# A change to a kernel

A Trainium2 kernel in raw Bass. Each change is traced through the code before it is run; then its result is given, and at the end why.

## The inputs

From the reference program:

~~~python
kernel_name = 'mk_prb_d1_jaxref_r8_6d0ed6'
~~~

The reference program's inputs, by name, type and shape:

~~~text
L0_attn_data: float32 [2, 1024, 512]
L0_attn_weight: float32 [512, 512]
L0_attn_mask: int32 [512, 512]
L0_ffn_w_gate: float32 [1376, 512]
L0_ffn_w_up: float32 [1376, 512]
L0_ffn_w_down: float32 [512, 1376]
L0_ffn_mlp_output_scale: float32 [512]
L0_ffn_lr_A: float32 [512, 64]
L0_ffn_lr_B: float32 [64, 512]
L0_ffn_up_reorder_index: int32 [512]
L0_ffn_down_reorder_index: int32 [1376]
~~~

## The kernel

This version passes the check below. Parts that the changes do not touch are left out, as marked.

~~~python
from contextlib import ExitStack
import concourse.bass as bass
from concourse import mybir
F32 = mybir.dt.float32
F16 = mybir.dt.float16
I32 = mybir.dt.int32
U32 = mybir.dt.uint32
ALU = mybir.AluOpType
ACT = mybir.ActivationFunctionType
AX = mybir.AxisListType
RMAX = bass.bass_isa.ReduceOp.max
P = 128
BLOCK = 16
SELECT = 128
MASK_BLOCK = 32
EPS = 1e-5
TOP = 448.0
LEVEL = 6.0
TINY = 1e-12
XS = 256.0
EXPONENT = 0x7F800000
HALF_BIT = 0x00400000
STEP = 2.0 ** 22
FLOOR = 1.5 * STEP
W1_TOP = 1024.0
LOW_CLIP = TINY * LEVEL
HIGH_CLIP = TOP * LEVEL
def blocks(ap):
    return ap.rearrange("p (b j) -> p b j", j=BLOCK)
def positive(n):
    return not isinstance(n, int) or n > 0
def spread(ap, nb):
    return ap.unsqueeze(2).broadcast_to([P, nb, BLOCK])
def ffn_kernel(nc, x, w_attn, mask, w_gate, w_up, w_down, out_scale, lr_a, lr_b, up_index, down_index, out,
               wdt_dram, acc_dram):
    bsz, q_len, D = x.shape
    T = bsz * q_len
    F = w_gate.shape[0]
    R = lr_a.shape[1]
    NT = T // P
    KT = D // P
    FT = -(-F // P)
    FL = F - (FT - 1) * P
    FP = FT * P
    NW = 2 * FT
    QX = D - SELECT
    QH = F - SELECT
    NBX = QX // BLOCK
    NBH = QH // BLOCK
    NBF = F // BLOCK
    CH = [(c, min(512, F - c)) for c in range(0, F, 512)]
    CT = [-(-n // P) for _, n in CH]
    CJ = [2 * sum(CT[:c]) for c in range(3)]
    TILES = [(m, sum(CT[:c]) + f) for c in range(3) for m in range(2) for f in range(CT[c])]
    GROUPS = [(g, min(4, FT - g)) for g in range(0, FT, 4)]
    NA = NT // 2
    assert NT == 16 and D == 512 and CT == [4, 4, 3] and len(GROUPS) == 3
    x_rows = x.rearrange("a s d -> (a s) d")
    out_rows = out.rearrange("a s d -> (a s) d").rearrange("(t p) d -> t p d", p=P)
    with ExitStack() as ctx:
        def sb(name, shape, dt):
            return ctx.enter_context(nc.sbuf_tensor(name, shape, dt))
        def sem(name):
            return ctx.enter_context(nc.semaphore(name))
        RH = sb("RH", [P, NT * F], F32)
        RW = sb("RW", [P, KT * NW * P], F32)
        RX = sb("RX", [P, NT * D], F32)
        RD = sb("RD", [P, FT * D], F32)
        hc = [RH[:, NT * at:NT * (at + n)].rearrange("p (t f) -> p t f", t=NT) for at, n in CH]
        x_raw = RH[:, 0:NT * D].rearrange("p (t d) -> p t d", t=NT)
        w_raw = RH[:, NT * D:(NT + NW) * D].rearrange("p (j d) -> p j d", j=NW)
        spare = [RH[:, (NT + NW + n) * D:(NT + NW + n + 1) * D] for n in range(4)]
        ws = spare[0:2]
        wth = [a.bitcast(F16).rearrange("p (s d) -> p s d", s=2) for a in spare[2:4]]
        assert (NT + NW + 4) * D <= NT * F
        side = RH[:, NT * D:NT * D + 3 * D]
        wq = [RW[:, D * CJ[c]:D * (CJ[c] + 2 * CT[c])].bitcast(F16).rearrange("p (s k n) -> p s k n", s=2, k=KT)
              for c in range(3)]
        at = 0
        def scratch(n):
            nonlocal at
            at += n
            return RW[:, at - n:at]
# ... lines 84 to 92 left out
        msum = scratch(2 * KT * D // MASK_BLOCK).rearrange("p (s b) -> p s b", s=2)
        assert at <= D * CJ[2]
        at = D * CJ[2]
        w1 = scratch(KT * D).bitcast(F16).rearrange("p (s k n) -> p s k n", s=2, k=KT)
        xs = [scratch(D) for _ in range(2)]
        assert at <= KT * NW * P
        at = 0
        ba, bz, bq = [None] * 2, [None] * 2, [None] * 2
        for p in range(2):
            ba[p], bz[p] = scratch(FP), scratch(FP)
            if p == 0:
                bq[p] = scratch(FP)
        assert at <= D * CJ[2]
        at = D * CJ[2]
        bq[1] = scratch(FP)
        xt = RX[:, :].bitcast(F16).rearrange("p (t s d) -> p t s d", t=NT, s=2)
# ... lines 109 to 119 left out
        qz = [sb(f"qz{p}", [P, QX], F32) for p in range(2)] + [side[:, D:D + QX]]
        qd = [sb(f"qd{p}", [P, D], F32) for p in range(2)] + [side[:, 2 * D:3 * D]]
        small = [sb(f"small{p}", [P, 3, NBH if p < 2 else NBX], F32) for p in range(3)]
        hb = sb("hb", [P, NT, NBF], F32)
        ones32 = hb[:, :, :].rearrange("p t b -> p (t b)")[:, 0:P]
        mv = sb("mv", [P, NT, 2], F32)
        rs = sb("rs", [P, 4, NT], F32)
        amx = sb("amx", [P, NT], F32)
        wmx = sb("wmx", [P, NW], F32)
        winv = sb("winv", [P, NW], F32)
        osc = sb("osc", [P, KT], F32)
        osn = sb("osn", [P, KT], F32)
        kd = sb("kd", [P, 2, KT], F32)
        sc = sb("sc", [P, 56], F32)
        ps = ctx.enter_context(nc.psum_tensor("ps", [P, 8, 512], F32))
        flat = ps[:, :, :].rearrange("p b n -> p (b n)")
        names = iter(range(56))
        def scalar():
            n = next(names)
            return sc[:, n:n + 1]
# ... lines 140 to 161 left out
        s_wdg = sem("w_down_gathered")
        s_xsc, s_wsc, s_dsc, s_hsc = (sem(f"{n}_scale_ready") for n in ("x", "gate_up", "down", "h"))
        w_rows, w_T1, w_h1, w_l1 = sem("w_rows"), sem("w_turned"), sem("w_split_high"), sem("w_split_low")
        a_mm, a_acc, a_st = sem("attn_product"), sem("attn_added"), sem("attn_stored")
# ... lines 166 to 170 left out
        class Quant:
            def __init__(self, n):
                self.P = sem(f"{n}_source_ready")
                self.bmax, self.t, self.iq = (sem(f"{n}_{s}") for s in ("bmax", "clipped", "inverse"))
                self.a, self.z, self.r = (sem(f"{n}_{s}") for s in ("scaled", "exponent", "magic"))
                self.w, self.q, self.dq = (sem(f"{n}_{s}") for s in ("shifted", "level", "dequantised"))
                self.kept, self.T = sem(f"{n}_kept"), sem(f"{n}_turned_back")
                self.hi, self.lo = sem(f"{n}_high"), sem(f"{n}_low")
        QW, QT, QD, QB = Quant("w"), Quant("x"), Quant("d"), Quant("h")
# ... lines 180 to 185 left out
        def tile_of(ap, t):
            return ap[:, bass.ds(t, 1), :].rearrange("p a d -> p (a d)")
        def xhalf(t, s):
            return xt[:, bass.ds(t, 1), s, :].rearrange("p a d -> p (a d)")
        def wqtile(c, j, s):
            return wq[c][:, s, :, bass.ds((j - CJ[c]) * P, P)]
        def four(ap):
            return ap.rearrange("p (k n) -> p k n", n=P)
        @block.sync
        def _(sp):
# ... lines 196 to 214 left out
            for f in range(FT):
                n = P if f < FT - 1 else FL
                sp.wait_ge(s_wdc, f + 1)
                sp.dma_start(wdt_dram[f * P:f * P + n, :], qd[f % 2][0:n, :]).then_inc(s_wds[f % 2], 16)
            with sp.Fori(0, NT) as t:
                sp.wait_ge(a_acc, t + 1)
# ... lines 221 to 223 left out
            def load(t, p):
                sp.dma_start(accb[p], acc_dram[bass.ds(t, 1)].rearrange("a p d -> p (a d)")).then_inc(b_ld[p], 16)
            def store(t, p):
                sp.wait_ge(b_out, t + 1)
                sp.dma_start(out_rows[bass.ds(t, 1)].rearrange("a p d -> p (a d)"), outb[p]).then_inc(b_st[p], 16)
# ... lines 229 to 271 left out
        def turn(dst, src):
            return nc.tensor.transpose(dst, src, ident[:, :])
        def turn4(dst, src):
            for k in range(KT):
                m = turn(dst[:, k * P:(k + 1) * P], src[:, k * P:(k + 1) * P])
            return m
        def three(dst, lh, ll, rh, rl, first, last):
            nc.tensor.matmul(dst, lh, rh, start=first, stop=False)
            nc.tensor.matmul(dst, lh, rl, start=False, stop=False)
            return nc.tensor.matmul(dst, ll, rh, start=False, stop=last)
        def xcol(t, s, k):
            return xt[:, bass.ds(t, 1), s, k * P:(k + 1) * P].rearrange("p a d -> p (a d)")
        @block.tensor
        def _(pe):
            pe.wait_ge(s_pool, 8)
            def norm_T(t, p):
                pe.wait_ge(n_xs, t + 1)
                if positive(t - 1):
                    pe.wait_ge(n_lo, t - 1)
                turn4(ps[:, 5 + p, :], xs[p]).then_inc(n_xT, 1)
# ... lines 292 to 315 left out
            for f in range(FT):
                n = P if f < FT - 1 else FL
                if f < 2:
                    pe.wait_ge(s_abc, 3 + f)
                else:
                    pe.wait_ge(s_wdc, f - 1)
                for c in range(KT):
                    m = turn(ps[0:n, 5 + f % 2, c * P:(c + 1) * P], wd_raw[:, c, f * P:f * P + n])
                m.then_inc(s_wdT, 1)
            def attn(t, p):
                if positive(t - 1):
                    pe.wait_ge(a_acc, t - 1)
                for k in range(KT):
                    m = three(ps[:, 3 + p, :], xcol(t, 0, k), xcol(t, 1, k), w1[:, 0, k, :], w1[:, 1, k, :],
                              k == 0, k == KT - 1)
                m.then_inc(a_mm, 1)
            def w_turn(j, p, bank):
                pe.wait_ge(w_rows, j + 1)
                if positive(j):
                    pe.wait_ge(w_l1, j)
                turn4(ps[:, bank, :], ws[p]).then_inc(w_T1, 1)
            def w_permute(j, p, bank):
                pe.wait_ge(w_l1, j + 1)
                for s in range(2):
                    for k in range(KT):
                        m = nc.tensor.matmul(ps[:, bank, :], wth[p][:, s, k * P:(k + 1) * P], onehot[:, k, :],
                                             start=(s + k == 0), stop=(s == 1 and k == KT - 1))
                m.then_inc(QW.P, 1)
            def turn_back(Z, j, src, bank):
                pe.wait_ge(Z.dq, j + 1)
                pe.wait_ge(Z.kept, j + 1)
                if positive(j):
                    pe.wait_ge(Z.lo, j)
                turn4(ps[:, bank, :], src).then_inc(Z.T, 1)
            def x_permute(t):
                if positive(t):
                    pe.wait_ge(QT.a, t)
                    pe.wait_ge(QT.kept, t)
                for s in range(2):
                    for k in range(KT):
                        m = nc.tensor.matmul(ps[:, 0, :], xcol(t, s, k), onehot[:, k, :],
                                             start=(s + k == 0), stop=(s == 1 and k == KT - 1))
                m.then_inc(QT.P, 1)
            def gate_up(c, t, p):
                n = CH[c][1]
                u = NT * c + t
                bank = (2, 2, 0)[c] + 2 * p
                if positive(u - 1):
                    pe.wait_ge(h_mul, u - 1)
                if c == 0:
                    pe.wait_ge(QT.lo, t + 1)
                for m in range(2):
                    cols = slice(m * CT[c] * P, m * CT[c] * P + n)
                    for k in range(KT):
                        last = three(ps[:, bank + m, 0:n], xcol(t, 0, k), xcol(t, 1, k),
                                     wq[c][:, 0, k, cols], wq[c][:, 1, k, cols], k == 0, k == KT - 1)
                last.then_inc(h_mm, 1)
            pe.wait_ge(s_w1f, KT)
            pe.wait_ge(s_w1l, 1)
            attn(0, 0)
            attn(1, 1)
            with pe.Fori(0, NA // 2 - 1) as i:
                attn(2 * i + 2, 0)
                attn(2 * i + 3, 1)
            J0 = CJ[1]
            w_turn(0, 0, 2)
            pe.wait_ge(s_onehot, KT)
            w_permute(0, 0, 0)
            w_turn(1, 1, 2)
            pe.wait_ge(s_abc, KT)
            w_permute(1, 1, 7)
            w_turn(2, 0, 2)
            for j in range(J0):
                if j + 2 < J0:
                    pe.wait_ge(QW.kept, j + 1)
                    pe.wait_ge(QW.a, j + 1)
                    w_permute(j + 2, j % 2, (0, 7)[j % 2])
                turn_back(QW, j, qd[j % 2], 1)
                if j + 3 < J0:
                    w_turn(j + 3, (j + 3) % 2, 2)
                attn(NA + j, j % 2)
            pe.wait_ge(QW.a, J0)
            pe.wait_ge(QW.kept, J0)
            w_turn(J0, 0, 7)
            x_permute(0)
            pe.wait_ge(QW.lo, J0)
            turn_back(QT, 0, qd[0], 1)
            x_permute(1)
            pe.wait_ge(a_acc, NT)
            pe.wait_ge(w_l1, J0)
            pe.wait_ge(s_wdc, FT)
            def pair0(i, last=False, more=True):
                t = 2 * i
                j = i + J0
                turn_back(QT, t + 1, qd[1], 1)
                if not last:
                    x_permute(t + 2)
                w_permute(j, 0, 7)
                gate_up(0, t, 0)
                if not last:
                    turn_back(QT, t + 2, qd[0], 1)
                    x_permute(t + 3)
                turn_back(QW, j, qd[2], 6)
                pe.wait_ge(QW.a, j + 1)
                w_turn(j + 1, 0, 7)
                gate_up(0, t + 1, 1)
            pair0(0)
            with pe.Fori(1, NT // 2 - 1) as i:
                pair0(i)
            pair0(NT // 2 - 1, last=True)
            J1 = CJ[2]
            def pair1(i, w=True, more=True):
                t = 2 * i
                j = i + J1
                if w:
                    w_permute(j, 0, 7)
                gate_up(1, t, 0)
                if w:
                    turn_back(QW, j, qd[0], 6)
                    if more:
                        w_turn(j + 1, 0, 7)
                gate_up(1, t + 1, 1)
            pe.wait_ge(QW.lo, J1)
            with pe.Fori(0, NW - J1 - 1) as i:
                pair1(i)
            pair1(NW - J1 - 1, more=False)
            with pe.Fori(NW - J1, NT // 2) as i:
                pair1(i, w=False)
            pe.wait_ge(s_wdg, 16 * FT)
            pe.wait_ge(QW.lo, NW)
            pe.wait_ge(QT.lo, NT)
            def turn_groups(Z, src, t, bank):
                for g, (f0, nf) in enumerate(GROUPS):
                    for f in range(f0, f0 + nf):
                        m = turn(ps[:, bank + g, (f - f0) * P:(f - f0 + 1) * P], src[:, f * P:(f + 1) * P])
                    m.then_inc(Z.T, 1)
            for c in range(KT):
                if c:
                    pe.wait_ge(QD.lo, 3 * c)
                if c == 0:
                    pe.wait_ge(h_mul, 2 * NT)
                for f in range(FT):
                    m = turn(flat[:, 5 * 512 + f * P:5 * 512 + (f + 1) * P], wd_rows[:, f, c, :])
                m.then_inc(QD.P, 1)
                for q in range(3):
                    gate_up(2, 4 * c + q, q % 2)
                pe.wait_ge(QD.dq, c + 1)
                pe.wait_ge(QD.kept, c + 1)
                turn_groups(QD, bq[0], c, 5)
                gate_up(2, 4 * c + 3, 1)
            def down(t, p):
                pe.wait_ge(QB.lo, 3 * t + 3)
                if positive(t - 1):
                    pe.wait_ge(b_out, t - 1)
                for f in range(FT):
                    cols = slice(f * P, (f + 1) * P)
                    m = three(ps[:, p, :].rearrange("p (c d) -> p c d", c=KT), ht[:, p, 0, cols], ht[:, p, 1, cols],
                              wd[:, f, :, 0, :], wd[:, f, :, 1, :], f == 0, f == FT - 1)
                m.then_inc(b_mm, 1)
            def b_turn(t, p):
                pe.wait_ge(QB.dq, t + 1)
                pe.wait_ge(QB.kept, t + 1)
                turn_groups(QB, bq[p], t, 2 + 3 * p)
            pe.wait_ge(h_mul, 3 * NT)
            pe.wait_ge(QD.lo, 3 * KT)
            b_turn(0, 0)
            b_turn(1, 1)
            down(0, 0)
            with pe.Fori(1, NT // 2) as i:
                b_turn(2 * i, 0)
                down(2 * i - 1, 1)
                b_turn(2 * i + 1, 1)
                down(2 * i, 0)
            down(NT - 1, 1)
        class Tile:
            def __init__(self, v, Z, t, src, nb, lo, hi, k, a, z, dq, sm, bmax=None):
                self.v, self.Z, self.t, self.src, self.nb = v, Z, t, src, nb
                self.lo, self.hi, self.k, self.a, self.z, self.dq, self.sm = lo, hi, k, a, z, dq, sm
                self.n = nb * BLOCK
                self.bmax = sm[:, 0, 0:nb] if bmax is None else bmax
            def maxima(self):
                self.v.wait_ge(self.Z.P, self.t + 1)
                nc.vector.tensor_reduce(self.bmax, blocks(self.src), AX.X, ALU.max,
                                        apply_absolute_value=True).then_inc(self.Z.bmax, 1)
            def clip(self, wait=True):
                if wait:
                    self.v.wait_ge(self.Z.bmax, self.t + 1)
                nc.vector.tensor_scalar(self.sm[:, 1, 0:self.nb], self.bmax, self.lo, self.hi,
                                        ALU.max, ALU.min).then_inc(self.Z.t, 1)
            def inverse(self):
                self.v.wait_ge(self.Z.t, self.t + 1)
                nc.vector.reciprocal(self.sm[:, 2, 0:self.nb], self.sm[:, 1, 0:self.nb]).then_inc(self.Z.iq, 1)
            def scaled(self):
                self.v.wait_ge(self.Z.iq, self.t + 1)
                parts = self.src if isinstance(self.src, list) else [self.src]
                at = 0
                for s in parts:
                    n = s.shape[-1]
                    b = at // BLOCK
                    m = nc.vector.scalar_tensor_tensor(
                        out=blocks(self.a[:, at:at + n]), in0=blocks(s), scalar=LEVEL,
                        in1=spread(self.sm[:, 2, b:b + n // BLOCK], n // BLOCK), op0=ALU.mult, op1=ALU.mult)
                    at += n
                m.then_inc(self.Z.a, 1)
            def exponent(self):
                self.v.wait_ge(self.Z.a, self.t + 1)
                nc.vector.tensor_scalar(self.z[:, 0:self.n].bitcast(I32), self.a[:, 0:self.n].bitcast(I32),
                                        EXPONENT, HALF_BIT, ALU.bitwise_and, ALU.bitwise_or).then_inc(self.Z.z, 1)
            def shifted(self):
                self.v.wait_ge(self.Z.r, self.t + 1)
                n = self.n
                nc.vector.scalar_tensor_tensor(out=self.a[:, 0:n], in0=self.z[:, 0:n], scalar=FLOOR,
                                               in1=self.a[:, 0:n], op0=ALU.add, op1=ALU.add).then_inc(self.Z.w, 1)
            def level(self):
                self.v.wait_ge(self.Z.w, self.t + 1)
                n = self.n
                nc.vector.scalar_tensor_tensor(out=self.a[:, 0:n], in0=self.z[:, 0:n], scalar=FLOOR,
                                               in1=self.a[:, 0:n], op0=ALU.add, op1=ALU.subtract,
                                               reverse1=True).then_inc(self.Z.q, 1)
            def dequantised(self):
                self.v.wait_ge(self.Z.q, self.t + 1)
                n = self.n
                nc.vector.scalar_tensor_tensor(out=blocks(self.dq[:, 0:n]), in0=blocks(self.a[:, 0:n]), scalar=self.k,
                                               in1=spread(self.sm[:, 1, 0:self.nb], self.nb), op0=ALU.mult,
                                               op1=ALU.mult).then_inc(self.Z.dq, 1)
            def head(self):
                self.maxima()
                self.clip()
                self.inverse()
                self.scaled()
                self.exponent()
            def tail(self):
                self.shifted()
                self.level()
                self.dequantised()
        def magic(act, Z, t, n, z):
            act.wait_ge(Z.z, t + 1)
            nc.scalar.activation(z[:, 0:n], z[:, 0:n], ACT.Relu, bias=nfloor, scale=STEP).then_inc(Z.r, 1)
        @block.vector
        def _(v):
            V = nc.vector
            steps = [0]
            def link(ins):
                steps[0] += 1
                ins.then_inc(s_dc, 1)
                v.wait_ge(s_dc, steps[0])
            V.memset(nfloor, -FLOOR).then_inc(s_norm, 1)
            for t in range(NT):
                if t % (NT // 4) == 0:
                    v.wait_ge(s_xl[t // (NT // 4)], 16)
                last = V.bn_stats(bst[:, t, :], x_raw[:, t, :])
            link(last)
            for t in range(NT):
                last = V.bn_aggr(mv[:, t, :], bst[:, t, :])
            link(last)
            link(V.tensor_scalar(rs[:, 0, :], mv[:, :, 1], EPS, None, ALU.add))
            V.tensor_copy(rs[:, 1, :], rs[:, 0, :]).then_inc(s_var, 1)
# ... lines 573 to 580 left out
            def norm_max(t, p):
                v.wait_ge(n_xs, t + 1)
                V.tensor_reduce(amx[:, bass.ds(t, 1)], xs[p], AX.X, ALU.max, apply_absolute_value=True).then_inc(n_mx, 1)
            def norm_low(t, p):
                v.wait_ge(n_hi, t + 1)
                V.scalar_tensor_tensor(out=xhalf(t, 1), in0=ps[:, 5 + p, :], scalar=XS, in1=xhalf(t, 0),
                                       op0=ALU.mult, op1=ALU.subtract).then_inc(n_lo, 1)
# ... lines 588 to 638 left out
            def acc(t, p):
                v.wait_ge(a_mm, t + 1)
                V.scalar_tensor_tensor(out=tile_of(x_raw, t), in0=ps[:, 3 + p, :], scalar=w1s, in1=tile_of(x_raw, t),
                                       op0=ALU.mult, op1=ALU.add).then_inc(a_acc, 1)
            v.wait_ge(s_wl, 16 * NW)
            v.wait_ge(s_w1s, 1)
            def w_max(j):
                return V.tensor_reduce(wmx[:, bass.ds(j, 1)], tile_of(w_raw, j), AX.X, ALU.max, apply_absolute_value=True)
            per = NW // (NA - 1)
            for j in range(NW - per * (NA - 1)):
                w_max(per * (NA - 1) + j)
            with v.Fori(0, (NA - 2) // 2) as i:
# ... lines 651 to 654 left out
            for q in range(per):
                last = w_max(per * (NA - 2) + q)
            link(last)
            for n, m, dst in ((3, 0, awg), (4, 1, awu)):
                cols = [(CJ[c] + m * CT[c], CT[c]) for c in range(3)]
                for c, (j0, w) in enumerate(cols):
                    last = V.tensor_reduce(rs[:, m, c:c + 1], wmx[:, j0:j0 + w], AX.X, ALU.max)
                link(last)
                V.tensor_reduce(dst, rs[:, m, 0:3], AX.X, ALU.max).then_inc(s_amax[n], 1)
            acc(NA - 2, 0)
# ... lines 665 to 672 left out
            for c in range(3):
                for m, s in enumerate((tmp, tmp2)):
                    j0 = CJ[c] + m * CT[c]
                    V.tensor_copy(winv[:, j0:j0 + CT[c]], s.broadcast_to([P, CT[c]])).then_inc(s_wsc, 1)
            V.tensor_tensor(xg, sx, swg, ALU.mult).then_inc(s_xsc, 1)
# ... lines 678 to 690 left out
            def low1(j, p, bank):
                v.wait_ge(w_h1, j + 1)
                V.tensor_tensor(wth[p][:, 1, :], ps[:, bank, :], wth[p][:, 0, :], ALU.subtract).then_inc(w_l1, 1)
            def low2(c, j, bank):
                v.wait_ge(QW.hi, j + 1)
                V.tensor_tensor(wqtile(c, j, 1), four(ps[:, bank, :]), wqtile(c, j, 0), ALU.subtract).then_inc(QW.lo, 1)
            def w_tile(j, b, bank):
                return Tile(v, QW, j, ps[:, bank, 0:QX], NBX, LOW_CLIP, HIGH_CLIP, 1.0 / LEVEL, qa[b], qz[b], qd[b],
                            small[b])
            for p in range(2):
                v.wait_ge(s_wds[p], 16 * ((FT + 1 - p) // 2))
            J0 = CJ[1]
            low1(0, 0, 2)
            low1(1, 1, 2)
            w_tile(0, 0, 0).head()
            for j in range(J0):
                now = w_tile(j, j % 2, (0, 7)[j % 2])
                new = w_tile(j + 1, 1 - j % 2, (7, 0)[j % 2]) if j + 1 < J0 else None
                if new:
                    new.maxima()
                now.shifted()
                if new:
                    new.clip()
                now.level()
                if new:
                    new.inverse()
                if j >= 2:
                    v.wait_ge(QW.T, j - 1)
                now.dequantised()
                if j >= 1:
                    low2(0, j - 1, 1)
                if new:
                    new.scaled()
                if j + 2 < J0:
                    low1(j + 2, j % 2, 2)
                if new:
                    new.exponent()
                if j >= 1:
                    acc(NA + j - 1, (j - 1) % 2)
            low1(J0, 0, 7)
            low2(0, J0 - 1, 1)
            acc(NT - 1, 1)
            v.wait_ge(s_xsc, 6)
            v.wait_ge(a_st, 16 * NT)
            def x_tile(t, p):
                return Tile(v, QT, t, ps[:, 0, 0:QX], NBX, lox, hix, k6x, qa[p], qz[p], qd[p], small[p])
            def x_tail(t, p):
                if isinstance(t, int) and t < 2:
                    v.wait_ge(QW.T, J0)
                else:
                    v.wait_ge(QT.T, t - 1)
                x_tile(t, p).tail()
            def x_low(t):
                v.wait_ge(QT.hi, t + 1)
                V.tensor_tensor(xhalf(t, 1), ps[:, 1, :], xhalf(t, 0), ALU.subtract).then_inc(QT.lo, 1)
            def h_mult(c, t, p):
                n = CH[c][1]
                u = NT * c + t
                v.wait_ge(h_silu, u + 1)
                V.scalar_tensor_tensor(out=tile_of(hc[c], t), in0=ps[:, (3, 3, 1)[c] + 2 * p, 0:n], scalar=xu,
                                       in1=tile_of(hc[c], t), op0=ALU.mult, op1=ALU.mult).then_inc(h_mul, 1)
            def h_max(c, t):
                at, n = CH[c]
                v.wait_ge(h_mul, NT * c + t + 1)
                V.tensor_reduce(hb[:, bass.ds(t, 1), at // BLOCK:(at + n) // BLOCK].rearrange("p a b -> p (a b)"),
                                blocks(tile_of(hc[c], t)), AX.X, ALU.max, apply_absolute_value=True).then_inc(h_red, 1)
            def x_half(t, p, done, ahead):
                if ahead > 0:
                    x_low(t + 1)
                if ahead > 1:
                    x_tile(t + 2, p).head()
                if done:
                    h_mult(0, t - 1, 1 - p)
                if ahead > 1:
                    x_tail(t + 2, p)
                if done:
                    h_max(0, t - 1)
            def pair0(i, first=False, last=False):
                t = 2 * i
                j = i + J0
                x_half(t, 0, not first, 1 if last else 2)
                w_tile(j, 2, 7).head()
                x_half(t + 1, 1, True, 0 if last else 2)
                if positive(j - J0):
                    v.wait_ge(QW.T, j)
                w_tile(j, 2, 7).tail()
                low1(j + 1, 0, 7)
                low2(1, j, 6)
            x_tile(0, 0).head()
            x_tail(0, 0)
            x_low(0)
            x_tile(1, 1).head()
            x_tail(1, 1)
            pair0(0, first=True)
            with v.Fori(1, NT // 2 - 1) as i:
                pair0(i)
            pair0(NT // 2 - 1, last=True)
            h_mult(0, NT - 1, 1)
            h_max(0, NT - 1)
            J1 = CJ[2]
            def pair1(i, first=False, w=True, more=True):
                t = 2 * i
                j = i + J1
                if not first:
                    h_mult(1, t - 1, 1)
                if w:
                    w_tile(j, 0, 7).head()
                if not first:
                    h_max(1, t - 1)
                if w:
                    if not first:
                        v.wait_ge(QW.T, j)
                    w_tile(j, 0, 7).tail()
                h_mult(1, t, 0)
                if w and more:
                    low1(j + 1, 0, 7)
                h_max(1, t)
                if w:
                    low2(2, j, 6)
            v.wait_ge(QT.T, NT)
            pair1(0, first=True)
            with v.Fori(1, NW - J1 - 1) as i:
                pair1(i)
            pair1(NW - J1 - 1, more=False)
            with v.Fori(NW - J1, NT // 2) as i:
                pair1(i, w=False)
            h_mult(1, NT - 1, 1)
            for b in bq[0:1]:
                V.memset(b[:, F:FP], 0.0).then_inc(s_zero, 1)
            h_max(1, NT - 1)
            v.wait_ge(s_dsc, 5)
            def lows(Z, t, bank, dst):
                for g, (f0, nf) in enumerate(GROUPS):
                    v.wait_ge(Z.hi, 3 * t + g + 1)
                    hi, lo = dst(f0, nf)
                    V.tensor_tensor(lo, four(ps[:, bank + g, 0:nf * P]), hi, ALU.subtract).then_inc(Z.lo, 1)
            def h_done(t, p):
                h_mult(2, t, p)
                h_max(2, t)
            for c in range(KT):
                d = Tile(v, QD, c, flat[:, 5 * 512:5 * 512 + QH], NBH, lod, hid, kd[:, 1, c:c + 1], ba[0], bz[0], bq[0],
                         small[0])
                d.head()
                h_done(4 * c, 0)
                if c:
                    v.wait_ge(QD.T, 3 * c)
                d.tail()
                h_done(4 * c + 1, 1)
                h_done(4 * c + 2, 0)
                lows(QD, c, 5, lambda f0, nf: (wd[:, f0:f0 + nf, c, 0, :], wd[:, f0:f0 + nf, c, 1, :]))
                h_done(4 * c + 3, 1)
            v.wait_ge(h_red, 3 * NT)
            V.tensor_reduce(ah, hb[:, :, :].rearrange("p t b -> p (t b)"), AX.X, ALU.max).then_inc(s_amax[6], 1)
            V.memset(bq[1][:, F:FP], 0.0).then_inc(s_zero, 1)
            v.wait_ge(s_gmax[6], 1)
            link(V.tensor_scalar(sh, gh, 1.0 / top, TINY, ALU.mult, ALU.max))
            link(V.reciprocal(k1h, sh))
            V.tensor_scalar(loh, sh, LOW_CLIP, None, ALU.mult).then_inc(s_hsc, 1)
            V.tensor_scalar(hih, sh, HIGH_CLIP, None, ALU.mult).then_inc(s_hsc, 1)
            V.tensor_scalar(k6h, k1h, 1.0 / LEVEL, None, ALU.mult).then_inc(s_hsc, 1)
            V.tensor_tensor(sdh, sh, sdo, ALU.mult).then_inc(s_hsc, 1)
            v.wait_ge(s_hsc, 4)
            def b_tile(t, p):
                parts = [tile_of(hc[c], t)[:, 0:min(n, QH - at)] for c, (at, n) in enumerate(CH)]
                return Tile(v, QB, t, parts, NBH, loh, hih, k6h, ba[p], bz[p], bq[p], small[p],
                            bmax=hb[:, bass.ds(t, 1), 0:NBH].rearrange("p a b -> p (a b)"))
            def b_low(t, p, g):
                f0, nf = GROUPS[g]
                v.wait_ge(QB.hi, 3 * t + g + 1)
                hi, lo = (four(ht[:, p, s, f0 * P:(f0 + nf) * P]) for s in range(2))
                V.tensor_tensor(lo, four(ps[:, 2 + 3 * p + g, 0:nf * P]), hi, ALU.subtract).then_inc(QB.lo, 1)
            def result(p, i):
                v.wait_ge(b_mm, 2 * i + p + 1)
                v.wait_ge(b_ld[p], 16 * (i + 1))
                if positive(i):
                    v.wait_ge(b_st[p], 16 * i)
                V.scalar_tensor_tensor(out=outb[p], in0=ps[:, p, :], scalar=sdh, in1=accb[p],
                                       op0=ALU.mult, op1=ALU.add).then_inc(b_out, 1)
            def b_step(t, p, lows=True, res=None, last=False):
                now, new = b_tile(t, p), None if last else b_tile(t + 1, 1 - p)
                now.shifted()
                if new:
                    new.clip(wait=False)
                now.level()
                if new:
                    new.inverse()
                if positive(t - 1):
                    v.wait_ge(QB.T, 3 * (t - 1))
                now.dequantised()
# ... lines 880 to 885 left out
                if lows:
                    b_low(t - 1, 1 - p, 1)
                    b_low(t - 1, 1 - p, 2)
                if res is not None:
                    result(p, res)
            first = b_tile(0, 0)
            first.clip(wait=False)
            first.inverse()
            first.scaled()
            first.exponent()
            b_step(0, 0, lows=False)
            b_step(1, 1)
            with v.Fori(1, NT // 2 - 1) as i:
                b_step(2 * i, 0, res=i - 1)
                b_step(2 * i + 1, 1, res=i - 1)
            b_step(NT - 2, 0, res=NT // 2 - 2)
            b_step(NT - 1, 1, res=NT // 2 - 2, last=True)
            for g in range(3):
                b_low(NT - 1, 1, g)
# ... lines 905 to 907 left out
        def _(act):
            A = nc.scalar
            act.wait_ge(s_var, 1)
            A.activation(rs[:, 1, :], rs[:, 1, :], ACT.Sqrt).then_inc(s_sqrt, 1)
            def norm(t, p):
                if positive(t - 1):
                    act.wait_ge(n_xT, t - 1)
                    act.wait_ge(n_mx, t - 1)
                A.activation(xs[p], tile_of(x_raw, t), ACT.Identity, scale=rs[:, 2, bass.ds(t, 1)],
                             bias=rs[:, 3, bass.ds(t, 1)]).then_inc(n_xs, 1)
            def norm_high(t, p):
                act.wait_ge(n_xT, t + 1)
                A.activation(xhalf(t, 0), ps[:, 5 + p, :], ACT.Copy, scale=XS).then_inc(n_hi, 1)
# ... lines 921 to 937 left out
            def wd_copy(f):
                n = P if f < FT - 1 else FL
                act.wait_ge(s_wdT, f + 1)
                if f >= 2:
                    act.wait_ge(s_wds[f % 2], 16 * (f // 2))
                A.activation(qd[f % 2][0:n, :], ps[0:n, 5 + f % 2, :], ACT.Copy).then_inc(s_wdc, 1)
            wd_copy(0)
            wd_copy(1)
# ... lines 946 to 948 left out
            for f in range(2, FT):
                wd_copy(f)
            act.wait_ge(s_wsc, 6)
            for p in range(2):
                act.wait_ge(s_wds[p], 16 * ((FT + 1 - p) // 2))
            def rows(j, p, single=False):
                if positive(j - 1):
                    act.wait_ge(w_T1, j if single else j - 1)
                A.activation(ws[p], tile_of(w_raw, j), ACT.Copy, scale=winv[:, bass.ds(j, 1)]).then_inc(w_rows, 1)
            def high1(j, p, bank, single=False):
                act.wait_ge(w_T1, j + 1)
                if positive(j - 1):
                    act.wait_ge(QW.P, j if single else j - 1)
                A.activation(wth[p][:, 0, :], ps[:, bank, :], ACT.Copy).then_inc(w_h1, 1)
            def high2(c, j, bank):
                act.wait_ge(QW.T, j + 1)
                A.activation(wqtile(c, j, 0), four(ps[:, bank, :]), ACT.Copy).then_inc(QW.hi, 1)
            def kept(Z, t, dst, bank, scale, free, n):
                act.wait_ge(Z.a, t + 1)
                if positive(n):
                    act.wait_ge(free, n)
                A.activation(dst[:, QX:D], ps[:, bank, QX:D], ACT.Copy, scale=scale).then_inc(Z.kept, 1)
            J0 = CJ[1]
            rows(0, 0)
            rows(1, 1)
            high1(0, 0, 2)
            rows(2, 0)
            high1(1, 1, 2)
            kept(QW, 0, qd[0], 0, 1.0, None, 0)
            magic(act, QW, 0, QX, qz[0])
            for j in range(J0):
                if j + 3 < J0:
                    rows(j + 3, (j + 3) % 2)
                if j + 2 < J0:
                    if j == 0:
                        act.wait_ge(s_w1l, 1)
                    high1(j + 2, j % 2, 2)
                if j >= 1:
                    high2(0, j - 1, 1)
                if j + 1 < J0:
                    p = 1 - j % 2
                    kept(QW, j + 1, qd[p], (0, 7)[p], 1.0, QW.T, j)
                    magic(act, QW, j + 1, QX, qz[p])
            rows(J0, 0, single=True)
            high1(J0, 0, 7, single=True)
            high2(0, J0 - 1, 1)
            act.wait_ge(s_xsc, 6)
            act.wait_ge(a_st, 16 * NT)
            def x_kept(t, p):
                first = isinstance(t, int) and t < 2
                kept(QT, t, qd[p], 0, k1x, QW.T if first else QT.T, J0 if first else t - 1)
            def x_high(t):
                act.wait_ge(QT.T, t + 1)
                A.activation(xhalf(t, 0), ps[:, 1, :], ACT.Copy).then_inc(QT.hi, 1)
            def silu(c, t, p):
                n = CH[c][1]
                act.wait_ge(h_mm, NT * c + t + 1)
                A.activation(tile_of(hc[c], t), ps[:, (2, 2, 0)[c] + 2 * p, 0:n], ACT.Silu, scale=xg).then_inc(h_silu, 1)
            x_kept(0, 0)
            magic(act, QT, 0, QX, qz[0])
            x_high(0)
            x_kept(1, 1)
            magic(act, QT, 1, QX, qz[1])
            def x_half(t, p, done, ahead):
                if ahead > 0:
                    x_high(t + 1)
                if ahead > 1:
                    x_kept(t + 2, p)
                    magic(act, QT, t + 2, QX, qz[p])
                if done:
                    silu(0, t - 1, 1 - p)
            def w_kept(j, dst):
                kept(QW, j, dst, 7, 1.0, QW.T, j)
            def pair0(i, first=False, last=False):
                t = 2 * i
                j = i + J0
                x_half(t, 0, not first, 1 if last else 2)
                rows(j + 1, 0, single=True)
                w_kept(j, qd[2])
                magic(act, QW, j, QX, qz[2])
                x_half(t + 1, 1, True, 0 if last else 2)
                high1(j + 1, 0, 7, single=True)
                high2(1, j, 6)
            pair0(0, first=True)
            with act.Fori(1, NT // 2 - 1) as i:
                pair0(i)
            pair0(NT // 2 - 1, last=True)
            silu(0, NT - 1, 1)
            J1 = CJ[2]
            def pair1(i, first=False, w=True, more=True):
                t = 2 * i
                j = i + J1
                if not first:
                    silu(1, t - 1, 1)
                if w:
                    w_kept(j, qd[0])
                    magic(act, QW, j, QX, qz[0])
                    if more:
                        rows(j + 1, 0, single=True)
                silu(1, t, 0)
                if w:
                    if more:
                        high1(j + 1, 0, 7, single=True)
                    high2(2, j, 6)
            act.wait_ge(QT.T, NT)
            pair1(0, first=True)
            with act.Fori(1, NW - J1 - 1) as i:
                pair1(i)
            pair1(NW - J1 - 1, more=False)
            with act.Fori(NW - J1, NT // 2) as i:
                pair1(i, w=False)
            silu(1, NT - 1, 1)
            act.wait_ge(s_dsc, 5)
            for c in range(KT):
                act.wait_ge(QD.a, c + 1)
                if c:
                    act.wait_ge(QD.T, 3 * c)
                A.activation(bq[0][:, QH:F], flat[:, 5 * 512 + QH:5 * 512 + F], ACT.Copy,
                             scale=kd[:, 0, c:c + 1]).then_inc(QD.kept, 1)
                magic(act, QD, c, QH, bz[0])
                for q in range(3):
                    silu(2, 4 * c + q, q % 2)
                for g, (f0, nf) in enumerate(GROUPS):
                    act.wait_ge(QD.T, 3 * c + g + 1)
                    A.activation(wd[:, f0:f0 + nf, c, 0, :], four(ps[:, 5 + g, 0:nf * P]), ACT.Copy).then_inc(QD.hi, 1)
                silu(2, 4 * c + 3, 1)
            act.wait_ge(s_hsc, 4)
            act.wait_ge(s_zero, 2)
            def b_kept(t, p):
                if positive(t - 1):
                    act.wait_ge(QB.T, 3 * (t - 1))
                at, n = CH[2]
                A.activation(bq[p][:, QH:F], tile_of(hc[2], t)[:, QH - at:n], ACT.Copy, scale=k1h).then_inc(QB.kept, 1)
            def b_highs(t, p):
                if positive(t - 1):
                    act.wait_ge(b_mm, t - 1)
                for g, (f0, nf) in enumerate(GROUPS):
                    act.wait_ge(QB.T, 3 * t + g + 1)
                    A.activation(four(ht[:, p, 0, f0 * P:(f0 + nf) * P]), four(ps[:, 2 + 3 * p + g, 0:nf * P]),
                                 ACT.Copy).then_inc(QB.hi, 1)
            b_kept(0, 0)
            magic(act, QB, 0, QH, bz[0])
            def b_step(t, p, last=False):
                if not last:
                    b_kept(t + 1, 1 - p)
                    magic(act, QB, t + 1, QH, bz[1 - p])
                b_highs(t, p)
            b_step(0, 0)
            b_step(1, 1)
            with act.Fori(1, NT // 2 - 1) as i:
                b_step(2 * i, 0)
                b_step(2 * i + 1, 1)
            b_step(NT - 2, 0)
            b_step(NT - 1, 1, last=True)
_INS = ['L0_attn_data', 'L0_attn_weight', 'L0_attn_mask', 'L0_ffn_w_gate', 'L0_ffn_w_up', 'L0_ffn_w_down',
        'L0_ffn_mlp_output_scale', 'L0_ffn_lr_A', 'L0_ffn_lr_B', 'L0_ffn_up_reorder_index',
        'L0_ffn_down_reorder_index']
def kernel(**inputs):
    import numpy as _np
    import concourse.bacc as _bacc
    from concourse import mybir as _mybir
    from concourse.bass_utils import run_bass_kernel_spmd as _run
    nc = _bacc.Bacc("TRN2", target_bir_lowering=False, num_devices=1)
    arrays, args = {}, []
    for name in _INS:
        a = _np.ascontiguousarray(inputs[name])
        arrays[f"in_{name}_dram"] = a
        args.append(nc.dram_tensor(f"in_{name}_dram", a.shape, _mybir.dt.from_np(a.dtype), kind="ExternalInput").ap())
    shape = inputs['L0_attn_data'].shape
    width, hidden = inputs['L0_ffn_w_down'].shape
    tiles = shape[0] * shape[1] // 128
    args.append(nc.dram_tensor("out_0_dram", shape, _mybir.dt.float32, kind="ExternalOutput").ap())
    args.append(nc.dram_tensor("w_down_turned_dram", (hidden, width), _mybir.dt.float32, kind="Internal").ap())
    args.append(nc.dram_tensor("acc_dram", (tiles, 128, width), _mybir.dt.float32, kind="Internal").ap())
# ... lines 1123 to 1126 left out
~~~

## The check

Each version is built for the chip and then run in the instruction-level simulator with its race detector on. The run must end, and the outputs must be finite and agree with the reference within bounds. A version can fail by a data race, a semaphore race, a deadlock, NaN or inf, wrong values, a read of memory that it has not written, or a refusal by the build. The simulator fills memory that was never written with NaN and refuses most reads of bytes that still belong to an earlier tile.

## Change 1, to the kernel above

~~~diff
--- before.py
+++ after.py
@@ -404,7 +404,7 @@
             pe.wait_ge(a_acc, NT)
             pe.wait_ge(w_l1, J0)
             pe.wait_ge(s_wdc, FT)
-            def pair0(i, last=False, more=True):
+            def pair0(i, last=False):
                 t = 2 * i
                 j = i + J0
                 turn_back(QT, t + 1, qd[1], 1)
@@ -415,10 +415,11 @@
                 if not last:
                     turn_back(QT, t + 2, qd[0], 1)
                     x_permute(t + 3)
-                turn_back(QW, j, qd[2], 6)
                 pe.wait_ge(QW.a, j + 1)
+                pe.wait_ge(QW.kept, j + 1)
                 w_turn(j + 1, 0, 7)
                 gate_up(0, t + 1, 1)
+                turn_back(QW, j, qd[2], 6)
             pair0(0)
             with pe.Fori(1, NT // 2 - 1) as i:
                 pair0(i)
@@ -430,11 +431,13 @@
                 if w:
                     w_permute(j, 0, 7)
                 gate_up(1, t, 0)
+                if w and more:
+                    pe.wait_ge(QW.a, j + 1)
+                    pe.wait_ge(QW.kept, j + 1)
+                    w_turn(j + 1, 0, 7)
+                gate_up(1, t + 1, 1)
                 if w:
                     turn_back(QW, j, qd[0], 6)
-                    if more:
-                        w_turn(j + 1, 0, 7)
-                gate_up(1, t + 1, 1)
             pe.wait_ge(QW.lo, J1)
             with pe.Fori(0, NW - J1 - 1) as i:
                 pair1(i)
@@ -755,27 +758,29 @@
                 V.tensor_reduce(hb[:, bass.ds(t, 1), at // BLOCK:(at + n) // BLOCK].rearrange("p a b -> p (a b)"),
                                 blocks(tile_of(hc[c], t)), AX.X, ALU.max, apply_absolute_value=True).then_inc(h_red, 1)
             def x_half(t, p, done, ahead):
-                if ahead > 0:
-                    x_low(t + 1)
-                if ahead > 1:
+                if ahead:
                     x_tile(t + 2, p).head()
                 if done:
                     h_mult(0, t - 1, 1 - p)
-                if ahead > 1:
+                if ahead:
                     x_tail(t + 2, p)
                 if done:
                     h_max(0, t - 1)
             def pair0(i, first=False, last=False):
                 t = 2 * i
                 j = i + J0
-                x_half(t, 0, not first, 1 if last else 2)
+                x_low(t + 1)
+                if not first:
+                    low2(1, j - 1, 6)
+                x_half(t, 0, not first, not last)
                 w_tile(j, 2, 7).head()
-                x_half(t + 1, 1, True, 0 if last else 2)
-                if positive(j - J0):
+                if not last:
+                    x_low(t + 2)
+                if not first:
                     v.wait_ge(QW.T, j)
                 w_tile(j, 2, 7).tail()
+                x_half(t + 1, 1, True, not last)
                 low1(j + 1, 0, 7)
-                low2(1, j, 6)
             x_tile(0, 0).head()
             x_tail(0, 0)
             x_low(0)
@@ -787,6 +792,7 @@
             pair0(NT // 2 - 1, last=True)
             h_mult(0, NT - 1, 1)
             h_max(0, NT - 1)
+            low2(1, CJ[2] - 1, 6)
             J1 = CJ[2]
             def pair1(i, first=False, w=True, more=True):
                 t = 2 * i
@@ -800,18 +806,18 @@
                 if w:
                     if not first:
                         v.wait_ge(QW.T, j)
+                        low2(2, j - 1, 6)
                     w_tile(j, 0, 7).tail()
                 h_mult(1, t, 0)
                 if w and more:
                     low1(j + 1, 0, 7)
                 h_max(1, t)
-                if w:
-                    low2(2, j, 6)
             v.wait_ge(QT.T, NT)
             pair1(0, first=True)
             with v.Fori(1, NW - J1 - 1) as i:
                 pair1(i)
             pair1(NW - J1 - 1, more=False)
+            low2(2, NW - 1, 6)
             with v.Fori(NW - J1, NT // 2) as i:
                 pair1(i, w=False)
             h_mult(1, NT - 1, 1)
@@ -1010,30 +1016,33 @@
             x_kept(1, 1)
             magic(act, QT, 1, QX, qz[1])
             def x_half(t, p, done, ahead):
-                if ahead > 0:
-                    x_high(t + 1)
-                if ahead > 1:
+                if done:
+                    silu(0, t - 1, 1 - p)
+                if ahead:
                     x_kept(t + 2, p)
                     magic(act, QT, t + 2, QX, qz[p])
-                if done:
-                    silu(0, t - 1, 1 - p)
             def w_kept(j, dst):
                 kept(QW, j, dst, 7, 1.0, QW.T, j)
             def pair0(i, first=False, last=False):
                 t = 2 * i
                 j = i + J0
-                x_half(t, 0, not first, 1 if last else 2)
+                x_high(t + 1)
+                if not first:
+                    high2(1, j - 1, 6)
+                x_half(t, 0, not first, not last)
                 rows(j + 1, 0, single=True)
                 w_kept(j, qd[2])
                 magic(act, QW, j, QX, qz[2])
-                x_half(t + 1, 1, True, 0 if last else 2)
+                if not last:
+                    x_high(t + 2)
+                x_half(t + 1, 1, True, not last)
                 high1(j + 1, 0, 7, single=True)
-                high2(1, j, 6)
             pair0(0, first=True)
             with act.Fori(1, NT // 2 - 1) as i:
                 pair0(i)
             pair0(NT // 2 - 1, last=True)
             silu(0, NT - 1, 1)
+            high2(1, CJ[2] - 1, 6)
             J1 = CJ[2]
             def pair1(i, first=False, w=True, more=True):
                 t = 2 * i
@@ -1041,20 +1050,21 @@
                 if not first:
                     silu(1, t - 1, 1)
                 if w:
+                    if not first:
+                        high2(2, j - 1, 6)
                     w_kept(j, qd[0])
                     magic(act, QW, j, QX, qz[0])
                     if more:
                         rows(j + 1, 0, single=True)
                 silu(1, t, 0)
-                if w:
-                    if more:
-                        high1(j + 1, 0, 7, single=True)
-                    high2(2, j, 6)
+                if w and more:
+                    high1(j + 1, 0, 7, single=True)
             act.wait_ge(QT.T, NT)
             pair1(0, first=True)
             with act.Fori(1, NW - J1 - 1) as i:
                 pair1(i)
             pair1(NW - J1 - 1, more=False)
+            high2(2, NW - 1, 6)
             with act.Fori(NW - J1, NT // 2) as i:
                 pair1(i, w=False)
             silu(1, NT - 1, 1)
~~~

### Trace

1. The diff, in order. Sizes: CT = [4,4,3], CJ = [0,8,16], so J0 = 8, J1 = 16, NW = 22, NT = 16.
   - PE `pair0`: drops an unused argument, adds a wait on QW.kept, and moves `turn_back(QW, j, qd[2], 6)` (bank 6) behind `w_turn` (bank 7) and the second `gate_up` (banks 4, 5).
   - PE `pair1`: the same with qd[0], with both waits QW.a and QW.kept.
   - Vector `x_half`/`pair0`: x_low (bank 1) is hoisted. low2 (bank 6, wq[1]) runs one trip late. The w tail now comes before the second x half. The QW.T wait tests `not first`.
   - Vector: `low2(1, 15, 6)` after the loop; `pair1` low2 one trip late; `low2(2, 21, 6)` after it.
   - Act: the mirror with x_high, high2 and silu first.

2. Bank 7 without the old intermediate turn. Could `w_turn(j+1, 0, 7)` overwrite a product still being read? The Vector readers are `maxima` and `scaled`; ScalarE reads columns QX:D in `kept`. PE waits QW.a >= j+1 and QW.kept >= j+1, in both pairs. The kept wait used to come from turn_back and is now explicit. Afterwards `w_permute(j+1)` waits w_l1 >= j+2, and low1 waits w_h1, so both readers are finished. Bank 7 is covered.

3. Bank 6. turn_back(j) waits QW.lo >= j, which is low2(j-1). That low2 waits QW.hi >= j, from high2(j-1), which waits QW.T >= j. Bank 6 thus has one user at a time. At trip 0, QW.lo >= 8 comes from `low2(0, J0 - 1, 1)`, already awaited.

4. Counts in pair0. low2(1, ·) runs for i = 1..7 with j-1 = 8..14, then 15 after the loop: eight columns, which wq[1] holds (2·4). high2 has the same list. x_low: 0 before, then t+1 and, unless last, t+2: 1,2,...,14, and 15 at the last trip. x_high matches. pair1: i = 1..5 gives 16..20, then 21. QW.lo ends at 22.

5. Deadlock, first trip (t = 0, j = 8). PE turns x1 (QT.T = 2), permutes x2 into bank 0, permutes w8 into bank 7, and runs gate_up(0,0), needing QT.lo >= 1. Vector does x_low(1) after x_high(1), then head of x2 (QT.P >= 3). Act has x_kept(2), waiting QT.a >= 3, then magic. Vector x_tail(2) waits QT.T >= 1. PE turn_back(QT,2) needs dq 3 and lo 2: both earlier. Vector head of w8, Act rows(9), w_kept(8), magic, x_high(2). Vector x_low(2), w tail, x head 3 (QT.P >= 4 from x_permute(3), which needs only QT.a and kept >= 3). PE w_turn(9), gate_up(0,1) with QT.lo >= 2, turn_back(QW,8) with dq 9. High1(9) and low1(9) close the trip.

6. Middle trip, i = 3 (t = 6, j = 11). PE's preceding turn_back(QW,10) wants dq 11, from the w tail of trip 2, and lo 10, from low2(9) at the start of trip 2. Act starts x_high(7) (QT.T >= 8), high2(10) (QW.T >= 11), silu(5) (h_mm >= 6, issued by PE in trip 2). Vector h_mult(5) waits h_silu >= 6, and Act issues silu before x_kept, whose inputs come from the Vector head ahead of h_mult. gate_up(0,6) wants h_mul >= 5, given by h_mult(4) in trip 2. gate_up(0,7) wants h_mul >= 6, given by h_mult(5) in this trip's first half. x_low(8) wants QT.hi 9 from x_high(8), which waits QT.T 9; turn_back(QT,8) needs dq 9 and lo 8, both from earlier Vector code. No cycle appears.

7. Last trip, i = 7 (t = 14, j = 15). No x work beyond x_low(15). PE skips x2/x3, takes w_turn(16) with w_rows >= 17 from rows(16), gate_up(0,15) with QT.lo >= 16 from x_low(15), and turn_back(QW,15). Vector then h_mult(15), h_max, low2(15); Act silu(15), high2(15). PE `pe.wait_ge(QW.lo, J1)` is satisfied with 16, before any read of wq[1].

8. pair1. Trip 0: j = 16, no low2, Vector and Act both wait QT.T >= 16 before touching qd[0], so qd[0]'s last QT read is finished. Middle trip, i = 2 (t = 4, j = 18): Act silu(1,3), high2(17) waiting QW.T >= 18; PE issued turn_back(17) last in trip 1, needing dq 18 and lo 17, low2(16) of trip 1. Vector head 18 comes before its QW.T wait and needs w_permute(18), which needs w_l1 >= 19 from trip 1. gate_up(1,5) needs h_mul >= 20, reached by h_mult(1,3) at the trip's start. Last: i = 5, turn_back(21) follows gate_up(1,11), h_mul >= 26 from h_mult(1,9); lo 21 from low2(20). The final high2 and low2 then complete.

9. Does a delayed read of qd[2] meet hc[1]? qa[2], qz[2] and qd[2] lie in `side`, RH 8192..9728, the bytes of hc[1] tiles 0..2, written by silu(1,0..2). Act issues `high2(1, CJ[2] - 1, 6)` before any silu(1,·). It waits QW.T >= 16, which follows turn_back(15)'s read of qd[2] and its QW.dq >= 16 wait, hence Vector's last use of qa[2] and qz[2]. Without this post-loop line the order would rest on h_mm alone; the Trainium skill's TensorE page says matmuls complete in program order, so that agrees too.

10. Same-engine reuse of small[2], qa[2], qz[2]. head(j) overwrites what tail(j-1) read. w_turn(j) no longer brings dq to low1(j), since w_turn moved ahead of turn_back. The low2(j-1) at the trip's start waits QW.hi >= j, through QW.T, and so dq >= j; ordered. In pair1 head(j) precedes low2(j-1), but it waits QW.P >= j+1, and PE issues w_permute(j) after turn_back(j-1), which waited dq >= j. Ordered by a semaphore there too.

11. ws[0] and wth[0]: rows(j+1) waits w_T1 >= j+1; high1(j+1) waits QW.P >= j+1; low1 follows w_h1. The writers still trail the readers. qd[0]/qd[1] for x: x_tail and x_kept wait QT.T >= t-1 of their tile, or QW.T >= J0 for tiles 0 and 1. qd[2]: QW.T >= j on both engines, except trip 0 on Vector, where qd[2] has had no earlier turn reader.

12. Bank 1: each turn_back(QT,t) waits QT.lo >= t, and x_low follows x_high. Bank 0: x_permute waits QT.a and QT.kept. gate_up(2) on banks 0..3 follows `pe.wait_ge(QW.lo, NW)` and `pe.wait_ge(QT.lo, NT)`; QD's banks 5..7 follow them too. No new operand form or engine is introduced, and each semaphore keeps its single incrementing engine.

13. Forecast. Riskiest is `w_turn(j + 1, 0, 7)` ahead of turn_back, closed by `pe.wait_ge(QW.kept, j + 1)` beside the QW.a wait; next is the hc[1] overlap of `side`, closed by the high2 after the loop. No fault was found in waits, counts or banks, so the version should pass.

Verdict before the run: it passes the check (chance of passing: 93 in 100).

### Result

The version passed the check.

## Why change 1 passed

A near version failed with a data race:

~~~text
PsumBankConflict: PSUM bank conflict (core 0): Activation READ(ps) and the earlier PE WRITE(ps) both use PSUM bank 7, partitions 0-31, and nothing orders them: the earlier instruction is PE instruction #536 and engine Activation is only synchronized with PE instructions through #497.
Prior Instruction I-985 :  PE Matmult out=[dt.float32@ps_set+3840:[[4096, 128], [1, 128]]] in=[dt.float32@ident_set:[[128, 128], [1, 128]], dt.float32@RH_set+19712:[[22016, 128], [1, 128]]] start_tensor_calc=True stop_tensor_calc=True is_transpose=True tile_size=(128, 128) tile_position=(0, 0) 
[cut]
~~~

From that version to this one:

~~~diff
--- before.py
+++ after.py
@@ -417,4 +417,5 @@
                     x_permute(t + 3)
                 pe.wait_ge(QW.a, j + 1)
+                pe.wait_ge(QW.kept, j + 1)
                 w_turn(j + 1, 0, 7)
                 gate_up(0, t + 1, 1)
@@ -433,4 +434,5 @@
                 if w and more:
                     pe.wait_ge(QW.a, j + 1)
+                    pe.wait_ge(QW.kept, j + 1)
                     w_turn(j + 1, 0, 7)
                 gate_up(1, t + 1, 1)
~~~

The riskiest spot is bank 7 in `pair0`. ScalarE's `kept` reads `ps[:, bank, QX:D]` only after `act.wait_ge(Z.a, t + 1)`. The same count releases PE's `pe.wait_ge(QW.a, j + 1)`, so that wait does not order the read before `w_turn(j + 1, 0, 7)`. Formerly `turn_back(QW, j, qd[2], 6)` stood ahead and supplied the kept wait. With it moved behind, `pe.wait_ge(QW.kept, j + 1)` must stand alone.

The near version lacks that line in both pairs. Its message names a PE transpose at ps+3840 = 7·512 + 256, bank 7, reading RH+19712 = 19456 + 256, the third block of `ws[0]`: `w_turn`. The Activation read is likely `kept`, since `high1` waits on w_T1. From #497 to #536 is 39 = 24 (`gate_up`) + 4 (`turn_back`) + 8 (`x_permute`) + 3, if only matmuls are counted. That fits `pair0`, with ScalarE known only up to the end of `w_permute`; `pair1` would give 27. The rule that nothing may leave two engines' accesses to one bank and quadrant unordered comes from the message and the Trainium skill's PSUM page.

On a chip. No chip run of this version is shown, and a pass in the simulator leaves that open.

The trace in hindsight. The forecast was right, and step 2 decided it: it names both readers of bank 7 and the explicit kept wait. One statement in step 9 is false: "Without this post-loop line the order would rest on h_mm alone". `pair1(0)` issues `w_kept(j, qd[0])` before `silu(1, t, 0)`, and its `kept` waits QW.T >= 16, which already follows the read of qd[2]. The fallback is therefore a semaphore as well. The same step places qa[2] in `side` on a left-out line; qz[2] and qd[2] are printed there. The counts recomputed in steps 4, 6, 7 and 8 hold. The pass settles the deadlock question of steps 5 to 8 for the simulator.

To carry over. When a block is moved behind an instruction that overwrites a PSUM bank, list every wait the block carried. Check that each engine still reading that bank is covered by a completion wait ahead of the overwrite, because a wait on one reader's count does not cover the other unless the counted reader had itself waited for the other.
